# A change to a kernel

A Trainium2 kernel in Tile for eight cores. Each change is traced through the code before it is run; then its result is given, and at the end why.

## The inputs

From the reference program:

~~~python
kernel_name = 'mk_flamingo_gated_d1_seqx_r4_d8b72b'
~~~

The reference program's inputs, by name, type and shape, before any split over the cores:

~~~text
x: bfloat16 [8, 512, 256]
ctx_1024: bfloat16 [8, 1024, 256]
g_xattn: bfloat16 [1]
g_ffn: bfloat16 [1]
L0_xattn_cos: bfloat16 [1024, 32]
L0_xattn_sin: bfloat16 [1024, 32]
L0_xattn_ln_lat_g: bfloat16 [256]
L0_xattn_ln_lat_b: bfloat16 [256]
L0_xattn_ln_ctx_g: bfloat16 [256]
L0_xattn_ln_ctx_b: bfloat16 [256]
L0_xattn_Wq: bfloat16 [256, 1024]
L0_xattn_Wkv: bfloat16 [256, 2048]
L0_xattn_Wo: bfloat16 [1024, 256]
L0_xattn_bo: bfloat16 [256]
L0_ffn_router_w: bfloat16 [64, 256]
L0_ffn_correction_bias: bfloat16 [64]
L0_ffn_up_w: bfloat16 [64, 256, 128]
L0_ffn_down_w: bfloat16 [64, 128, 256]
L0_ffn_shared_up_w: bfloat16 [256, 512]
L0_ffn_shared_down_w: bfloat16 [512, 256]
~~~

## The kernel

This version passes the check below.

~~~python
from contextlib import ExitStack
import concourse.bass as bass
import concourse.tile as tile
from concourse import mybir
from concourse.masks import make_identity
F32 = mybir.dt.float32
BF = mybir.dt.bfloat16
ACT = mybir.ActivationFunctionType
ALU = mybir.AluOpType
AX = mybir.AxisListType
PSUM = bass.MemoryType.PSUM
DRAM = bass.MemoryType.DRAM
CLIP = 11.0
E_LO = 2.789468092868925e-10
EPS = 1e-5
def input_shard_spec():
    b = ("core_a", "core_b", "hbm")
    return {"x": (b, None, None), "ctx_1024": (b, None, None)}
def kernel(tc, ins, outs):
    nc = tc.nc
    V, S, G, T, SY = nc.vector, nc.scalar, nc.gpsimd, nc.tensor, nc.sync
    out = outs[0]
    def after(ins_, dep):
        tc.add_manual_dep(ins_.ins, dep.ins.name,
                          mybir.DependencyInfo(mybir.DependencyClass.Sync, mybir.DependencyReason.DATA),
                          reason="pace the load")
    es = ExitStack()
    con = es.enter_context(tc.tile_pool(name="con", bufs=1))
    pp = es.enter_context(tc.tile_pool(name="pp", bufs=2, space=PSUM))
    dr = es.enter_context(tc.tile_pool(name="dr", bufs=1, space=DRAM))
    eb = ExitStack()
    pb = eb.enter_context(tc.tile_pool(name="pb", bufs=1, side="right"))
    wb = eb.enter_context(tc.tile_pool(name="wb", bufs=2, side="right"))
    ea = ExitStack()
    pa = ea.enter_context(tc.tile_pool(name="pa", bufs=1))
    wa = ea.enter_context(tc.tile_pool(name="wa", bufs=2))
    idf = con.tile([128, 128], F32, name="idf")
    idb = con.tile([128, 128], BF, name="idb")
    make_identity(nc, idf[:])
    G.tensor_copy(idb[:], idf[:])
    mhalf = con.tile([128, 4], F32, name="mhalf")
    V.memset(mhalf[:], -0.5)
    warm = con.tile([128, 2], F32, name="warm")
    S.activation(warm[:], mhalf[:, 0:2], ACT.Exp)
    kT = pb.tile([128, 8, 1024], BF, name="kT")
    zw = kT[:, 0, 0:512]
    V.memset(zw, 0.0)
    sgn = con.tile([128, 1], F32, name="sgn")
    for r in range(4):
        V.memset(sgn[r * 32:(r + 1) * 32, :], -1.0 if r % 2 == 0 else 1.0)
    ctx = pa.tile([128, 8, 256], BF, name="ctx")
    x = pa.tile([128, 4, 256], BF, name="x")
    wkv = pa.tile([128, 2, 2048], BF, name="wkv")
    wq = pa.tile([128, 2, 1024], BF, name="wq")
    wo = con.tile([128, 8, 256], BF, name="wo")
    cs = pa.tile([128, 2, 8, 32], BF, name="cs")
    lnp = pa.tile([128, 4, 2], BF, name="lnp")
    gts = con.tile([128, 2], BF, name="gts")
    bo = pa.tile([128, 256], BF, name="bo")
    rw = con.tile([64, 256], BF, name="rw")
    cbias = con.tile([128, 64], BF, name="cbias")
    upw = con.tile([128, 64, 2, 128], BF, name="upw")
    dnw = con.tile([128, 64, 256], BF, name="dnw")
    suw = con.tile([128, 2, 512], BF, name="suw")
    sdw = con.tile([128, 4, 256], BF, name="sdw")
    cin = ins["ctx_1024"][0, :, :].rearrange("(p i) d -> p i d", i=8)
    for c in range(4):
        SY.dma_start(out=ctx[:, 2 * c:2 * c + 2, :], in_=cin[:, 2 * c:2 * c + 2, :])
    S.dma_start(out=cs[:, 0], in_=ins["L0_xattn_cos"][:, :].rearrange("(p i) d -> p i d", i=8))
    S.dma_start(out=cs[:, 1], in_=ins["L0_xattn_sin"][:, :].rearrange("(p i) d -> p i d", i=8))
    S.dma_start(out=x[:], in_=ins["x"][0, :, :].rearrange("(p i) d -> p i d", i=4))
    for j, nm in enumerate(("ln_ctx_g", "ln_ctx_b", "ln_lat_g", "ln_lat_b")):
        G.dma_start(out=lnp[:, j, :], in_=ins["L0_xattn_" + nm][:].rearrange("(p h) -> p h", h=2))
    wkvv = ins["L0_xattn_Wkv"][:, :].rearrange("(p h) c -> p h c", h=2)
    wqv = ins["L0_xattn_Wq"][:, :].rearrange("(p h) c -> p h c", h=2)
    SY.dma_start(out=wkv[:, :, 0:512], in_=wkvv[:, :, 0:512])
    SY.dma_start(out=wq[:, :, 0:512], in_=wqv[:, :, 0:512])
    SY.dma_start(out=wkv[:, :, 1024:1536], in_=wkvv[:, :, 1024:1536])
    SY.dma_start(out=wkv[:, :, 512:1024], in_=wkvv[:, :, 512:1024])
    SY.dma_start(out=wkv[:, :, 1536:2048], in_=wkvv[:, :, 1536:2048])
    SY.dma_start(out=wq[:, :, 512:1024], in_=wqv[:, :, 512:1024])
    SY.dma_start(out=gts[:, 0:1], in_=ins["g_xattn"][None, :].to_broadcast([128, 1]))
    SY.dma_start(out=gts[:, 1:2], in_=ins["g_ffn"][None, :].to_broadcast([128, 1]))
    SY.dma_start(out=bo[:], in_=ins["L0_xattn_bo"][None, :].to_broadcast([128, 256]))
    def late_loads():
        SY.dma_start(out=cbias[:], in_=ins["L0_ffn_correction_bias"][None, :].to_broadcast([128, 64]))
        SY.dma_start(out=rw[:], in_=ins["L0_ffn_router_w"][:, :])
        SY.dma_start(out=wo[:], in_=ins["L0_xattn_Wo"][:, :].rearrange("(k p) c -> p k c", p=128))
        SY.dma_start(out=suw[:], in_=ins["L0_ffn_shared_up_w"][:, :].rearrange("(p h) c -> p h c", h=2))
        SY.dma_start(out=sdw[:], in_=ins["L0_ffn_shared_down_w"][:, :].rearrange("(k p) c -> p k c", p=128))
    def load_experts(c, dep):
        e0 = c * 8
        a = G.dma_start(out=upw[:, e0:e0 + 8],
                        in_=ins["L0_ffn_up_w"][e0:e0 + 8].rearrange("e (p h) c -> p e h c", h=2))
        b = G.dma_start(out=dnw[:, e0:e0 + 8], in_=ins["L0_ffn_down_w"][e0:e0 + 8].rearrange("e p c -> p e c"))
        after(a, dep)
        after(b, dep)
    from concourse.mybir import EngineType as ET
    es.enter_context(tc.manual_schedule(engines={ET.PE, ET.Activation, ET.DVE}))
    def ln_stats(pool, src, tiles, nm):
        n = len(tiles)
        st = pool.tile([128, n, 6], F32, name=nm + "st")
        mv = pool.tile([128, n, 2], F32, name=nm + "mv")
        for k, i in enumerate(tiles):
            V.bn_stats(st[:, k, :], src[:, i, :])
        for k in range(n):
            V.bn_aggr(mv[:, k, :], st[:, k, :])
        return mv
    ln32 = pa.tile([128, 4, 2], F32, name="ln32")
    chat = pa.tile([128, 8, 256], BF, name="chat")
    ctxT = pa.tile([128, 2, 1024], BF, name="ctxT")
    latT = pa.tile([128, 2, 512], BF, name="latT")
    cs4 = pa.tile([128, 2, 8, 4, 32], BF, name="cs4")
    for c in range(2):
        for r in range(4):
            S.copy(cs4[:, c, :, r, :], cs[:, c])
    csT = pa.tile([128, 2, 1024], BF, name="csT")
    def cs_half(c, half):
        pt = pp.tile([128, 512], BF, name="pt", tag="gen")
        for i in range(4):
            T.transpose(pt[:, i * 128:(i + 1) * 128], cs4[:, c, half * 4 + i].rearrange("p r d -> p (r d)"), idb[:])
        dst = csT[:, c, half * 512:(half + 1) * 512]
        if c == 0:
            S.copy(dst, pt[:])
        else:
            V.tensor_scalar(dst, pt[:], sgn[:, 0:1], None, ALU.mult)
    lst = {}
    def stats(q):
        mv = ln_stats(pa, ctx, (2 * q, 2 * q + 1), f"c{q}")
        ve = pa.tile([128, 2], F32, name=f"cve{q}")
        V.tensor_scalar(ve[:], mv[:, :, 1], EPS, None, ALU.add)
        rs = pa.tile([128, 2], F32, name=f"crs{q}")
        G.tensor_tensor(rs[:], ve[:], mhalf[:, 0:2], ALU.pow)
        lst[q] = (mv, rs)
    def hat(q):
        mv, rs = lst[q]
        for k in range(2):
            i = 2 * q + k
            V.tensor_scalar(chat[:, i, :], ctx[:, i, :], mv[:, k, 0:1], rs[:, k:k + 1], ALU.subtract, ALU.mult)
    def ctx_tr(q):
        pt = pp.tile([128, 2, 256], BF, name="pt", tag="gen")
        for h in range(2):
            for k in range(2):
                T.transpose(pt[:, h, k * 128:(k + 1) * 128], chat[:, 2 * q + k, h::2], idb[:])
        for h in range(2):
            S.activation(ctxT[:, h, q * 256:(q + 1) * 256], pt[:, h, :], ACT.Identity,
                         bias=ln32[:, 1, h:h + 1], scale=ln32[:, 0, h:h + 1])
    xst = {}
    def x_stats():
        mv = ln_stats(pa, x, range(4), "x")
        ve = pa.tile([128, 4], F32, name="xve")
        V.tensor_scalar(ve[:], mv[:, :, 1], 1.0 + EPS, EPS * EPS, ALU.mult, ALU.add)
        rs = pa.tile([128, 4], F32, name="xrs")
        G.tensor_tensor(rs[:], ve[:], mhalf[:], ALU.pow)
        xst[0] = (mv, rs)
    xhat = pa.tile([128, 4, 256], BF, name="xhat")
    def x_hat():
        mv, rs = xst[0]
        for i in range(4):
            V.tensor_scalar(xhat[:, i, :], x[:, i, :], mv[:, i, 0:1], rs[:, i:i + 1], ALU.subtract, ALU.mult)
    def lat_half(h):
        pt = pp.tile([128, 512], BF, name="pt", tag="gen")
        for i in range(4):
            T.transpose(pt[:, i * 128:(i + 1) * 128], xhat[:, i, h::2], idb[:])
        if h == 0:
            S.activation(latT[:, h, :], pt[:], ACT.Identity, bias=ln32[:, 3, h:h + 1], scale=ln32[:, 2, h:h + 1])
        else:
            V.tensor_scalar(latT[:, h, :], pt[:], ln32[:, 2, h:h + 1], ln32[:, 3, h:h + 1], ALU.mult, ALU.add)
    th = con.tile([128, 2], F32, name="th")
    vv = pb.tile([128, 8, 16, 65], BF, name="vv")
    G.memset(vv[:, :, :, 64:65], 1.0)
    qT = pb.tile([128, 8, 512], BF, name="qT")
    attnT = [con.tile([128, 8, 256], BF, name=f"attnT{i}") for i in range(2)]
    rot = [0]
    def ptile(nm):
        rot[0] += 1
        if rot[0] % 3 == 0:
            return pp.tile([128, 512], F32, name=nm, tag="y", bufs=1)
        return pp.tile([128, 512], F32, name=nm, tag="gen")
    def vpiece(c, st):
        pv = ptile("pv")
        for h in range(2):
            T.matmul(pv[:], ctxT[:, h, st * 128:(st + 1) * 128], wkv[:, h, 1024 + c * 512:1024 + (c + 1) * 512],
                     start=(h == 0), stop=(h == 1))
        dst = vv[:, st, c * 8:(c + 1) * 8, 0:64]
        s_ = pv[:].rearrange("p (a b) -> p a b", b=64)
        if st % 2 == 0:
            S.copy(dst, s_)
        else:
            V.tensor_copy(dst, s_)
    krs = {}
    def kpiece(p, c):
        if c == 0:
            krs[p] = wa.tile([128, 1024], BF, name="kr")
        kr = krs[p]
        pk = ptile("pk")
        for h in range(2):
            T.matmul(pk[:], wkv[:, h, p * 128:(p + 1) * 128], ctxT[:, h, c * 512:(c + 1) * 512],
                     start=(h == 0), stop=(h == 1))
        S.copy(kr[:, c * 512:(c + 1) * 512], pk[:])
        if c == 1:
            ks = wa.tile([128, 1024], BF, name="ks")
            krs[p] = (kr, ks)
            for b in range(4):
                o = b ^ 1
                (SY if b % 2 == 0 else G).dma_start(out=ks[b * 32:(b + 1) * 32, :], in_=kr[o * 32:(o + 1) * 32, :])
    def qpiece(p, hf):
        pq = ptile("pq") if hf == 0 else pp.tile([128, 512], F32, name="pq", tag="gen")
        n0 = hf * 256
        for h in range(2):
            T.matmul(pq[:, 0:256], wq[:, h, p * 128:(p + 1) * 128], latT[:, h, n0:n0 + 256], start=(h == 0), stop=(h == 1))
        V.tensor_copy(qT[:, p, n0:n0 + 256], pq[:, 0:256])
    def rope1(p):
        t1 = wa.tile([128, 1024], BF, name="t1")
        dep = V.tensor_tensor(t1[:], krs[p][0][:], csT[:, 0, :], ALU.mult)
        if p >= 2:
            load_experts(p - 2, dep)
        krs[p] = (t1, krs[p][1])
    def rope2(p):
        t1, ks = krs[p]
        t2 = wa.tile([128, 1024], BF, name="t2")
        V.tensor_tensor(t2[:], ks[:], csT[:, 1, :], ALU.mult)
        krs[p] = (t1, t2)
    def rope3(p):
        t1, t2 = krs.pop(p)
        V.tensor_tensor(kT[:, p, :], t1[:], t2[:], ALU.add)
    sc_, pe_, pc_, av_, at_ = {}, {}, {}, {}, {}
    def dec(g):
        return g // 32, (g // 4) % 8, g % 4
    def qk(g):
        hf, p, u = dec(g)
        sc = pp.tile([128, 2, 2, 256], F32, name="sc", tag="sc")
        for s2 in range(2):
            st = 2 * u + s2
            for hh in range(2):
                a = hh * 64
                T.matmul(sc[:, hh, s2, :], kT[a:a + 64, p, st * 128:(st + 1) * 128],
                         qT[a:a + 64, p, hf * 256:hf * 256 + 256], start=True, stop=True)
        pe = wb.tile([128, 2, 2, 256], BF, name="pe", bufs=3)
        S.activation(pe[:], sc[:], ACT.Exp, bias=-CLIP, scale=0.125)
        pe_[g] = pe
    def clip(g):
        pc = wb.tile([128, 2, 2, 256], BF, name="pc", bufs=4)
        V.tensor_scalar(pc[:], pe_.pop(g)[:], 1.0, E_LO, ALU.min, ALU.max)
        pc_[g] = pc
    def avm(g):
        hf, p, u = dec(g)
        if u == 0:
            av_[0] = pp.tile([128, 2, 2, 65], F32, name="av", tag="av", bufs=1)
        av, pc = av_[0], pc_.pop(g)
        for s2 in range(2):
            for hh in range(2):
                for nt in range(2):
                    T.matmul(av[:, hh, nt, :], pc[:, hh, s2, nt * 128:(nt + 1) * 128],
                             vv[:, 2 * u + s2, 2 * p + hh, :], start=(u + s2 + hh + nt == 0),
                             stop=(u == 3 and s2 == 1), skip_group_check=True)
        if u == 3:
            rc = wb.tile([128, 2, 2, 1], F32, name="rc")
            V.reciprocal(rc[:], av[:, :, :, 64:65])
            attn = wb.tile([128, 2, 2, 64], BF, name="attn")
            V.tensor_tensor(attn[:].rearrange("p n h d -> p h n d"), av[:, :, :, 0:64],
                            rc[:].to_broadcast([128, 2, 2, 64]), ALU.mult)
            at_[g] = attn
    def fin(g):
        hf, p, u = dec(g)
        attn = at_.pop(g)
        pt = pp.tile([128, 256], BF, name="pta", tag="gen")
        for nt in range(2):
            T.transpose(pt[:, nt * 128:(nt + 1) * 128], attn[:, nt].rearrange("p h d -> p (h d)"), idb[:])
        V.tensor_copy(attnT[hf][:, p, :], pt[:])
    def spin(n):
        pz = pp.tile([128, 512], F32, name="pz", tag="av", bufs=1)
        for _ in range(n):
            T.matmul(pz[:], zw[:, 0:128], zw, start=True, stop=True)
    spin(9)
    S.copy(ln32[:, 0:2], lnp[:, 0:2])
    stats(0)
    stats(1)
    hat(0)
    ctx_tr(0)
    cs_half(0, 0)
    spin(1)
    stats(2)
    hat(1)
    ctx_tr(1)
    cs_half(0, 1)
    kpiece(0, 0)
    stats(3)
    hat(2)
    spin(1)
    ctx_tr(2)
    hat(3)
    ctx_tr(3)
    spin(2)
    kpiece(0, 1)
    x_stats()
    S.copy(ln32[:, 2:4], lnp[:, 2:4])
    x_hat()
    cs_half(1, 0)
    cs_half(1, 1)
    rope1(0)
    lat_half(0)
    lat_half(1)
    qpiece(0, 0)
    kpiece(1, 0)
    kpiece(1, 1)
    rope2(0)
    rope3(0)
    vpiece(0, 0)
    vpiece(0, 1)
    late_loads()
    S.activation(th[:], gts[:], ACT.Tanh)
    xb = con.tile([128, 4, 256], F32, name="xb")
    def make_xb():
        tbo = pa.tile([128, 256], F32, name="tbo")
        V.tensor_scalar(tbo[:], bo[:], th[:, 0:1], None, ALU.mult)
        dep = V.tensor_tensor(xb[:], x[:], tbo[:].unsqueeze(1).to_broadcast([128, 4, 256]), ALU.add)
        load_experts(6, dep)
        load_experts(7, dep)
    fills = {}
    def put(slot, *fs):
        fills.setdefault(slot, []).extend(fs)
    lates = {}
    def late(slot, *fs):
        lates.setdefault(slot, []).extend(fs)
    put(0, lambda: vpiece(0, 2))
    late(0, lambda: rope1(1))
    late(1, lambda: rope2(1))
    late(2, lambda: rope3(1))
    put(1, lambda: vpiece(0, 3), lambda: kpiece(2, 0))
    put(2, lambda: vpiece(0, 4), lambda: kpiece(2, 1), lambda: qpiece(1, 0))
    late(3, lambda: rope1(2))
    late(5, lambda: rope2(2))
    late(6, lambda: rope3(2))
    put(3, lambda: vpiece(0, 5))
    put(4, lambda: vpiece(0, 6))
    put(5, lambda: vpiece(0, 7), lambda: qpiece(2, 0))
    for p in range(3, 8):
        put(4 * p - 9, lambda p=p: kpiece(p, 0))
        put(4 * p - 8, lambda p=p: kpiece(p, 1))
        put(4 * p - 6, lambda p=p: qpiece(p, 0))
        late(4 * p - 7, lambda p=p: rope1(p))
        late(4 * p - 5, lambda p=p: rope2(p))
        late(4 * p - 4, lambda p=p: rope3(p))
    for i, s0 in enumerate((6, 9, 10, 13, 14, 17, 18, 18)):
        put(s0, lambda i=i: vpiece(1, i))
    for p in range(8):
        put(21 + p + p // 2, lambda p=p: qpiece(p, 1))
    late(27, make_xb)
    x1 = con.tile([128, 4, 256], F32, name="x1")
    rT = con.tile([128, 2, 64], F32, name="rT")
    xTb = [con.tile([128, 2, 256], BF, name=f"xTb{i}") for i in range(2)]
    cBs = {}
    def trans(hf, pool, pf):
        if hf == 0:
            rwf = pf.tile([64, 256], F32, name="rwf")
            V.tensor_copy(rwf[:], rw[:])
            pt = pp.tile([128, 2, 64], F32, name="ptr", tag="gen")
            for h in range(2):
                T.transpose(pt[:, h, :], rwf[:, h::2], idf[0:64, 0:64])
            V.tensor_copy(rT[:], pt[:])
        mv1 = pf.tile([128, 2, 2], F32, name=f"mv1{hf}")
        st1 = pf.tile([128, 2, 6], F32, name=f"st1{hf}")
        vt = pf.tile([128, 2], F32, name=f"vt{hf}")
        frs = pf.tile([128, 2], F32, name=f"frs{hf}")
        po = [None, None]
        def wo_(nt):
            po[nt] = pp.tile([128, 256], F32, name="po", tag="gen")
            for k in range(8):
                T.matmul(po[nt][:], attnT[hf][:, k, nt * 128:(nt + 1) * 128], wo[:, k, :], start=(k == 0), stop=(k == 7))
        def x1_(nt):
            V.scalar_tensor_tensor(x1[:, 2 * hf + nt, :], po[nt][:], th[:, 0:1], xb[:, 2 * hf + nt, :], ALU.mult, ALU.add)
        def bn_(nt):
            V.bn_stats(st1[:, nt, :], x1[:, 2 * hf + nt, :])
        wo_(0)
        yield
        x1_(0)
        wo_(1)
        yield
        bn_(0)
        x1_(1)
        yield
        V.bn_aggr(mv1[:, 0, :], st1[:, 0, :])
        bn_(1)
        V.bn_aggr(mv1[:, 1, :], st1[:, 1, :])
        V.tensor_scalar(vt[:], mv1[:, :, 1], EPS, None, ALU.add)
        G.tensor_tensor(frs[:], vt[:], mhalf[:, 0:2], ALU.pow)
        yield
        yield
        xn = pf.tile([128, 2, 256], F32, name="xn", tag="xn")
        for i in range(2):
            V.tensor_scalar(xn[:, i, :], x1[:, 2 * hf + i, :], mv1[:, i, 0:1], frs[:, i:i + 1],
                            ALU.subtract, ALU.mult)
        yield
        yield
        xTf = pf.tile([128, 2, 256], F32, name="xTf", tag="xTf")
        pt = pp.tile([128, 2, 256], F32, name="ptf", tag="gen")
        for h in range(2):
            for i in range(2):
                T.transpose(pt[:, h, i * 128:(i + 1) * 128], xn[:, i, h::2], idf[:])
        yield
        S.copy(xTf[:], pt[:])
        V.tensor_copy(xTb[hf][:], pt[:])
        yield
        yield
        plg = pp.tile([128, 2, 64], F32, name="plg", tag="gen")
        for i in range(2):
            for h in range(2):
                T.matmul(plg[:, i, :], xTf[:, h, i * 128:(i + 1) * 128], rT[:, h, :], start=(h == 0), stop=(h == 1))
        tl = lambda n, *sh, dt=F32: pf.tile([128, *sh], dt, name=n, tag="r_" + n)
        sco = tl("sco", 2, 64)
        S.activation(sco[:], plg[:], ACT.Exp, scale=-1.0)
        yield
        sfc = tl("sfc", 2, 64)
        V.tensor_scalar(sco[:], sco[:], 1.0, None, ALU.add)
        V.reciprocal(sco[:, 0, :], sco[:, 0, :])
        yield
        V.reciprocal(sco[:, 1, :], sco[:, 1, :])
        V.tensor_tensor(sfc[:], sco[:], cbias[:].unsqueeze(1).to_broadcast([128, 2, 64]), ALU.add)
        yield
        a = sfc[:].rearrange("p i (g e) -> p (i g) e", e=8)
        t8 = tl("t8", 16, 8)
        for k in range(16):
            V.max(t8[:, k, :], a[:, k, :])
            if k % 6 == 5:
                yield
        gs = tl("gs", 2, 8)
        V.tensor_tensor(gs[:].rearrange("p i g -> p (i g)"), t8[:, :, 0], t8[:, :, 1], ALU.add)
        g8 = tl("g8", 2, 8)
        yield
        for i in range(2):
            V.max(g8[:, i, :], gs[:, i, :])
        gm = tl("gm", 2, 8)
        V.tensor_tensor(gm[:], gs[:], g8[:, :, 3:4].to_broadcast([128, 2, 8]), ALU.is_ge)
        yield
        msk = tl("msk", 2, 64)
        V.tensor_tensor(msk[:].rearrange("p i (g e) -> p (i g) e", e=8), a,
                        gm[:].rearrange("p i g -> p (i g)").unsqueeze(2).to_broadcast([128, 16, 8]), ALU.mult)
        m8, rp = tl("m8", 2, 8), tl("rep", 2, 64)
        for i in range(2):
            V.max(m8[:, i, :], msk[:, i, :])
        yield
        for i in range(2):
            V.match_replace(rp[:, i, :], m8[:, i, :], msk[:, i, :], -1e30)
        w = tl("w", 2, 64)
        V.tensor_tensor(w[:], rp[:], msk[:], ALU.is_lt)
        yield
        V.tensor_tensor(w[:], w[:], sco[:], ALU.mult)
        ws = tl("ws", 2)
        V.tensor_reduce(ws[:], w[:], AX.X, ALU.add)
        yield
        V.tensor_scalar(ws[:], ws[:], 1e-20, 0.4, ALU.add, ALU.mult)
        wr = tl("wr", 2, 1)
        V.reciprocal(wr[:, :, 0], ws[:])
        cmb = tl("cmb", 2, 64, dt=BF)
        V.tensor_tensor(cmb[:], w[:], wr[:].to_broadcast([128, 2, 64]), ALU.mult)
        yield
        yield
        pc = pp.tile([64, 256], BF, name="pcT", tag="gen")
        for i in range(2):
            T.transpose(pc[:, i * 128:(i + 1) * 128], cmb[:, i, :], idb[:])
        yield
        cT = con.tile([64, 256], BF, name=f"cT{hf}")
        V.tensor_copy(cT[:], pc[:])
        cd = dr.tile([64, 256], BF, name=f"cd{hf}")
        SY.dma_start(out=cd[:], in_=cT[:])
        cB = pool.tile([128, 64, 256], BF, name=f"cB{hf}")
        cBs[hf] = cB
        for c in range(8):
            SY.dma_start(out=cB[:, c * 8:(c + 1) * 8, :],
                         in_=cd[c * 8:(c + 1) * 8, :].unsqueeze(0).to_broadcast([128, 8, 256]))
    NE = 68
    pools = {}
    class Ffn:
        def __init__(self, t0, nt, steps, ytag, lag):
            self.t0, self.nt, self.blocks, self.lag = t0, nt, steps, lag
            self.y = pp.tile([128, nt, 256], F32, name=f"y{t0}", tag=ytag, bufs=1)
            self.j = 0
            self.hs = {}
        def up(self, j):
            bl, tag, pool = self.blocks[j]
            work = pools[pool]
            n, hf, N = len(bl), self.t0 // 2, self.nt * 128
            n0 = (self.t0 % 2) * 128
            sc = pp.tile([128, n, N], F32, name="u", tag=tag)
            for k, b in enumerate(bl):
                for h in range(2):
                    wt = suw[:, h, b * 128:(b + 1) * 128] if b < 4 else upw[:, b - 4, h, :]
                    T.matmul(sc[:, k, :], wt, xTb[hf][:, h, n0:n0 + N], start=(h == 0), stop=(h == 1))
            r = work.tile([128, n, N], BF, name="r")
            S.activation(r[:], sc[:], ACT.Relu)
            hh = work.tile([128, n, N], BF, name="hh")
            if bl[-1] < 4:
                V.tensor_tensor(hh[:], r[:], r[:], ALU.mult)
            else:
                q = work.tile([128, n, N], BF, name="q")
                if hf == 0 and pool == "g" and j % 2:
                    S.activation(q[:], r[:], ACT.Square)
                else:
                    V.tensor_tensor(q[:], r[:], r[:], ALU.mult)
                V.tensor_tensor(hh[:], q[:], cBs[hf][:, bl[0] - 4:bl[0] - 4 + n, n0:n0 + N], ALU.mult)
            self.hs[j] = hh
        def down(self, j):
            hh = self.hs.pop(j)
            for k, b in enumerate(self.blocks[j][0]):
                wt = sdw[:, b, :] if b < 4 else dnw[:, b - 4, :]
                for i in range(self.nt):
                    T.matmul(self.y[:, i, :], hh[:, k, i * 128:(i + 1) * 128], wt,
                             start=(b == 0 and i == 0), stop=(b == NE - 1), skip_group_check=True)
        def step(self):
            nj = len(self.blocks)
            j = self.j
            if j >= nj + self.lag:
                return False
            if j < nj:
                self.up(j)
            if j >= self.lag:
                self.down(j - self.lag)
            self.j += 1
            return True
        def finish(self):
            while self.step():
                pass
            t0, nt = self.t0, self.nt
            yo = con.tile([128, nt * 256], BF, name=f"yo{t0}")
            V.scalar_tensor_tensor(yo[:], self.y[:].rearrange("p a b -> p (a b)"), th[:, 1:2],
                                   x1[:, t0:t0 + nt, :].rearrange("p a b -> p (a b)"), ALU.mult, ALU.add)
            return yo
    def emit(t0, nt, yo):
        ev = pg.tile([128, 8, nt * 256], BF, name=f"ev{t0}", tag=f"ev{nt}")
        with tc.collective(replica_groups=[list(range(8))], shared_outs=[ev[:]], sems=1) as cc:
            (recv,) = cc.sems
            inc = cc.remote_dma_broadcast_einops(ev[:], yo[:], remote_sem=recv, repeat="R p f -> S p R f")
            cc.wait_inc(recv, inc, acquire=[ev[:]])
        SY.dma_start(out=out[:, :, :].rearrange("r (p i) d -> p r (i d)", i=4)[:, :, t0 * 256:(t0 + nt) * 256],
                     in_=ev[:])
    LAG = 3
    st = {}
    seqA = {}
    for s in (48, 52):
        seqA[s] = 1
    for g in range(64):
        if g == 34:
            ea.close()
            ef = ExitStack()
            pf = ef.enter_context(tc.tile_pool(name="pf", bufs=1, reuse_waits="tile"))
            wf = ef.enter_context(tc.tile_pool(name="wf", bufs=3, reuse_waits="tile"))
            pools["f"] = wf
            st["t"] = trans(0, pf, pf)
        qk(g)
        for f in fills.get(g, ()):
            f()
        if g >= LAG:
            avm(g - LAG)
        if g >= 1:
            clip(g - 1)
        if g % 4 == LAG % 4 and g > 4:
            fin(g - LAG - 1)
        for f in lates.get(g, ()):
            f()
        if g >= 36 and st["t"]:
            next(st["t"], None)
        for _ in range(seqA.get(g, 0)):
            if "f" not in st:
                st["f"] = Ffn(0, 2, [([2 * j, 2 * j + 1], "gen", "f") for j in range(7)]
                              + [([2 * j, 2 * j + 1], "sc", "g") for j in range(7, 34)], "y", 2)
            st["f"].step()
    fA = st["f"]
    clip(63)
    avm(61)
    avm(62)
    avm(63)
    fA.step()
    fin(63)
    eb.close()
    eg = ExitStack()
    pg = eg.enter_context(tc.tile_pool(name="pg", bufs=1, side="right", reuse_waits="tile"))
    wg = eg.enter_context(tc.tile_pool(name="wg", bufs=3, side="right", reuse_waits="tile"))
    pools["g"] = wg
    for _ in trans(1, pg, pf):
        fA.step()
    emit(0, 2, fA.finish())
    bl = [[0, 1, 2, 3]] + [list(range(b, min(b + 8, NE))) for b in range(4, 60, 8)] + [[60, 61, 62, 63], [64, 65], [66, 67]]
    f2 = Ffn(2, 1, [(b, "sc", "g") for b in bl[:-3] + [list(range(60, 68))]], "av", 2)
    emit(2, 1, f2.finish())
    f3 = Ffn(3, 1, [(b, "sc", "g") for b in bl], "y", 2)
    emit(3, 1, f3.finish())
    eg.close()
    ef.close()
    es.close()
~~~

## The check

Each version is built for the chip and then run in the instruction-level simulator with its race detector on. The run must end, and the outputs must be finite and agree with the reference within bounds. A version can fail by a data race, a semaphore race, a deadlock, NaN or inf, wrong values, a read of memory that it has not written, or a refusal by the build. The simulator fills memory that was never written with NaN and refuses most reads of bytes that still belong to an earlier tile. Tile gives a tile its slot at its first write; tiles of one tag take their slots in the order in which the code first writes them, while other ready work may be reordered; a deadlock over slots is found when the kernel is built.

## Change 1, to the kernel above

~~~diff
--- before.py
+++ after.py
@@ -12,6 +12,7 @@
 DRAM = bass.MemoryType.DRAM
 CLIP = 11.0
 E_LO = 2.789468092868925e-10
+R_MAX_BITS = 0x49742400
 EPS = 1e-5
 def input_shard_spec():
     b = ("core_a", "core_b", "hbm")
@@ -224,6 +225,7 @@
     def rope3(p):
         t1, t2 = krs.pop(p)
         V.tensor_tensor(kT[:, p, :], t1[:], t2[:], ALU.add)
+    rcs = [con.tile([128, 8, 2, 2, 1], F32, name=f"rcs{i}") for i in range(2)]
     sc_, pe_, pc_, av_, at_ = {}, {}, {}, {}, {}
     def dec(g):
         return g // 32, (g // 4) % 8, g % 4
@@ -255,11 +257,11 @@
                              vv[:, 2 * u + s2, 2 * p + hh, :], start=(u + s2 + hh + nt == 0),
                              stop=(u == 3 and s2 == 1), skip_group_check=True)
         if u == 3:
-            rc = wb.tile([128, 2, 2, 1], F32, name="rc")
-            V.reciprocal(rc[:], av[:, :, :, 64:65])
+            rc = rcs[hf][:, p]
+            V.reciprocal(rc, av[:, :, :, 64:65])
             attn = wb.tile([128, 2, 2, 64], BF, name="attn")
             V.tensor_tensor(attn[:].rearrange("p n h d -> p h n d"), av[:, :, :, 0:64],
-                            rc[:].to_broadcast([128, 2, 2, 64]), ALU.mult)
+                            rc.to_broadcast([128, 2, 2, 64]), ALU.mult)
             at_[g] = attn
     def fin(g):
         hf, p, u = dec(g)
@@ -268,6 +270,60 @@
         for nt in range(2):
             T.transpose(pt[:, nt * 128:(nt + 1) * 128], attn[:, nt].rearrange("p h d -> p (h d)"), idb[:])
         V.tensor_copy(attnT[hf][:, p, :], pt[:])
+    grd = {}
+    def guard_a(hf):
+        m1 = con.tile([128, 1], F32, name=f"gm{hf}")
+        V.tensor_reduce(m1[:], rcs[hf][:].rearrange("p a b c o -> p (a b c o)"), AX.X, ALU.max)
+        grd[hf] = m1
+    def guard_b(hf):
+        pt = pp.tile([1, 128], F32, name="ptg", tag="gen")
+        T.transpose(pt[:], grd[hf][:], idf[:])
+        grd[hf] = pt
+    def guard_c(hf):
+        m2 = con.tile([1, 1], F32, name=f"gx{hf}")
+        V.tensor_reduce(m2[:], grd[hf][:], AX.X, ALU.max)
+        grd[hf] = m2
+    def guard_d(hf, otag):
+        rv = nc.values_load(grd[hf][:].bitcast(mybir.dt.int32),
+                            engines=[ET.PE, ET.Activation, ET.DVE, ET.Pool, ET.SP],
+                            skip_runtime_bounds_check_because="only compared with a constant")
+        with tc.If(rv >= R_MAX_BITS):
+            redo(hf, otag)
+    def redo(hf, otag):
+        for p in range(8):
+            attn = wb.tile([128, 2, 2, 64], BF, name="attn")
+            for hh in range(2):
+                a = hh * 64
+                for nt in range(2):
+                    n0 = hf * 256 + nt * 128
+                    sc = pp.tile([128, 2, 512], F32, name="sc", tag="sc")
+                    for c in range(2):
+                        T.matmul(sc[:, c, :], qT[a:a + 64, p, n0:n0 + 128], kT[a:a + 64, p, c * 512:(c + 1) * 512],
+                                 start=True, stop=True)
+                    t = wb.tile([128, 1024], BF, name="pe", bufs=3)
+                    sc1 = sc[:].rearrange("p a b -> p (a b)")
+                    nm = wb.tile([128, 1], F32, name="nm")
+                    V.tensor_reduce(nm[:], sc1, AX.X, ALU.max)
+                    V.tensor_scalar(nm[:], nm[:], 8.0 * CLIP, -8.0 * CLIP, ALU.min, ALU.max)
+                    V.tensor_scalar(nm[:], nm[:], -0.125, None, ALU.mult)
+                    V.tensor_scalar(sc1, sc1, 8.0 * CLIP, -8.0 * CLIP, ALU.min, ALU.max)
+                    S.activation(t[:], sc1, ACT.Exp, bias=nm[:, 0:1], scale=0.125)
+                    pt = pp.tile([128, 1024], BF, name="ptr", tag="gen")
+                    for st in range(8):
+                        T.transpose(pt[:, st * 128:(st + 1) * 128], t[:, st * 128:(st + 1) * 128], idb[:])
+                    pc = wb.tile([128, 1024], BF, name="pc", bufs=4)
+                    V.tensor_copy(pc[:], pt[:])
+                    ov = pp.tile([128, 65], F32, name="ov", tag=otag, bufs=1)
+                    for st in range(8):
+                        T.matmul(ov[:], pc[:, st * 128:(st + 1) * 128], vv[:, st, 2 * p + hh, :],
+                                 start=(st == 0), stop=(st == 7))
+                    rr = wb.tile([128, 1], F32, name="rr")
+                    V.reciprocal(rr[:], ov[:, 64:65])
+                    V.tensor_scalar(attn[:, nt, hh, :], ov[:, 0:64], rr[:, 0:1], None, ALU.mult)
+            pt = pp.tile([128, 256], BF, name="pta", tag="gen")
+            for nt in range(2):
+                T.transpose(pt[:, nt * 128:(nt + 1) * 128], attn[:, nt].rearrange("p h d -> p (h d)"), idb[:])
+            V.tensor_copy(attnT[hf][:, p, :], pt[:])
     def spin(n):
         pz = pp.tile([128, 512], F32, name="pz", tag="av", bufs=1)
         for _ in range(n):
@@ -460,7 +516,7 @@
         for i in range(2):
             T.transpose(pc[:, i * 128:(i + 1) * 128], cmb[:, i, :], idb[:])
         yield
-        cT = con.tile([64, 256], BF, name=f"cT{hf}")
+        cT = con.tile([64, 256], BF, name=f"cT{hf}", tag="cT")
         V.tensor_copy(cT[:], pc[:])
         cd = dr.tile([64, 256], BF, name=f"cd{hf}")
         SY.dma_start(out=cd[:], in_=cT[:])
@@ -537,7 +593,7 @@
     LAG = 3
     st = {}
     seqA = {}
-    for s in (48, 52):
+    for s in (50, 54):
         seqA[s] = 1
     for g in range(64):
         if g == 34:
@@ -558,12 +614,20 @@
             fin(g - LAG - 1)
         for f in lates.get(g, ()):
             f()
-        if g >= 36 and st["t"]:
+        if g == 35:
+            guard_a(0)
+        if g == 36:
+            guard_b(0)
+        if g == 37:
+            guard_c(0)
+        if g == 38:
+            guard_d(0, "y")
+        if g >= 39 and st["t"]:
             next(st["t"], None)
         for _ in range(seqA.get(g, 0)):
             if "f" not in st:
-                st["f"] = Ffn(0, 2, [([2 * j, 2 * j + 1], "gen", "f") for j in range(7)]
-                              + [([2 * j, 2 * j + 1], "sc", "g") for j in range(7, 34)], "y", 2)
+                st["f"] = Ffn(0, 2, [([2 * j, 2 * j + 1], "gen", "f") for j in range(10)]
+                              + [([2 * j, 2 * j + 1], "sc", "g") for j in range(10, 34)], "y", 2)
             st["f"].step()
     fA = st["f"]
     clip(63)
@@ -572,6 +636,13 @@
     avm(63)
     fA.step()
     fin(63)
+    guard_a(1)
+    fA.step()
+    guard_b(1)
+    fA.step()
+    guard_c(1)
+    fA.step()
+    guard_d(1, "av")
     eb.close()
     eg = ExitStack()
     pg = eg.enter_context(tc.tile_pool(name="pg", bufs=1, side="right", reuse_waits="tile"))
~~~

### Trace

1. The diff, hunk by hunk.
 - `R_MAX_BITS = 0x49742400`: an integer constant, the fp32 pattern of 1e6.
 - `rcs`: two `con` tiles [128,8,2,2,1] F32, 128 bytes per partition each.
 - `avm`: the reciprocal goes to `rcs[hf][:, p]`; the `wb` tag `rc` goes.
 - `guard_a`..`guard_d`: `con` tiles `gm`, `gx`, a PSUM tile `ptg` under tag `gen`, a register load on five engines, a `tc.If`.
 - `redo`: tags `attn`, `sc`, `pe`, `nm`, `gen`, `pc`, `rr`, and `otag`, which is `y` or `av`.
 - `cT` gets the shared tag `cT`.
 - `seqA` moves from 48, 52 to 50, 54; `trans(0)` starts at g = 39; the first ten `Ffn` blocks use `gen`/`f`.
 - After the loop come guards for hf = 1 with two more `fA.step()`.

2. Space. `con` gains 256 bytes for `rcs` and four small tiles, at 32 bytes of padding each 128, so 384. The shared `cT` tag takes away one [64,256] BF slot, 512 bytes, so `con` shrinks by 128. `wb` loses `rc` (2 × 32) and gains `nm` and `rr` (4 × 32), so it grows by 64. `t` is 1024 × 2 = 2048 bytes, as is the old `pe`; `pc` likewise. The net is below the passing total.

3. PSUM. Tags: `gen` 2 × one bank, `sc` 2 × two banks, `y` one, `av` one: eight banks. New tiles: `ptg` 512 bytes, `pt` [128,1024] BF 2048 bytes, `sc` [128,2,512] F32 4096 bytes, `ov` 260 bytes. No tag grows, and each matmul writes at most 512 fp32 in one bank.

4. Who writes `rcs` before `guard_a(0)`? It runs at g = 35. `avm(31)` runs at g = 34 (LAG 3), and dec(31) is hf 0, p 7, u 3. The closing groups 3, 7, ..., 31 write p = 0..7, so all 32 values per partition exist. For hf = 1, `avm(63)` precedes `guard_a(1)`. Nothing unwritten is read.

5. Guard operands. `T.transpose(pt[:], grd[hf][:], idf[:])` takes [128,1] F32 to [1,128] F32 with a 128 × 128 identity; dtypes match. `guard_c` reduces one PSUM row with max into [1,1] in SBUF: one PSUM input, fp32. `ptg` is written at g = 36 and read at g = 37, and no other `gen` tile is written in between (`fin` runs at 35 and 39). `rcs` is positive, so comparing bit patterns as integers is monotone. The internals of `values_load` and `bitcast` are not printed.

6. Can the If starve for slots at g = 38, given that nothing outside may interleave with it?
 - `pe`, 3 slots: only `pe(38)` is pending, because `clip(37)` has already run. Two are free.
 - `pc`, 4 slots: 36 and 37 are pending. Two are free.
 - `attn`, 2 slots: `avm(35)` at g = 38 makes `at_[35]`, and its reader `fin(35)` comes at g = 39. One slot is held over the whole block. `redo` needs one `attn` per p, and its `pta` transposes release it before the next p. One slot suffices, since slots come from a free pool at first write.
 - `sc`: `sc(38)` is read only by its Exp, already issued. `gen`: none pending.
 - `y`: the last `ptile` users are `kpiece(7, 1)` at 20 and `vpiece` at 18; `qpiece(p,1)` uses `gen`. `fA`'s `y` is first written at g = 50. The bank is free.
 - `av`: closed at `avm(35)`; the next starts at g = 39.

7. The same at the second guard. After `fin(63)`, no `pe`, `pc` or `attn` is pending and `av` has been read. `fA` holds `y` with an open sum, and `redo(1, "av")` goes to another bank, so its `start=True` cannot clear the written-bits of `y`; the Trainium skill's PSUM page limits that clearing to the bank written. `kT`, `qT`, `vv` and `wb` are still open, since `eb.close()` follows.

8. Does the Python order of `trans(0)` still feed `Ffn`? The generator needs 24 `next` calls; the 1st comes at g = 39, the 24th at g = 62. `xTb[0]` is written in the 9th, g = 47; `Ffn` j = 0 comes at g = 50. j = 0 and 1 use blocks 0..3, which take the branch without `cBs`. j = 2 is the step after `avm(63)`, when `cBs[0]` was set at g = 62. That is one iteration of margin, enough.

9. `gen` order with the shifted generator. `po0` is written at g = 39 after `fin(35)`, read at g = 40 before `wo_(1)`; `po1` is read at g = 41. `ptf` is written at 46 and read at 47; `fin(43)` at 47 runs before that `next` and uses the second slot, with its own copy freeing it. `pcT` at 61 is read at 62. At most two are live.

10. Steps after the loop. j = 2, 3, 4 run before `pools["g"]` exists; blocks below 10 name `"f"`, so no missing key. During `trans(1)`, j = 5..9 use `gen`: j = 5 beside `po0`, j = 6 beside `po1`, then no transpose tile through the fifth yield. `trans(1)` opens `ptf` at its eighth yield, when `Ffn` is on `sc`. The `hh` tiles have three slots for a lag of 2. `trans(1)` makes 23 steps, so j reaches 27 of 36, and `finish` does the rest.

11. `cT`: `cT1`'s write must wait for the DMA of `cT0` to `cd0`. That DMA depends on nothing in `trans(1)`, so no cycle.

12. `redo` itself, should it run. Both operands of the score matmul start at partition a = 0 or 64. The clamp to ±88 and scale 0.125 reproduce the ±11 clip of the main path, and subtracting the row maximum cancels in the division. `attn[:, nt, hh, :]` has the layout that `fin` uses, and `wo_(0)` at g = 39 reads `attnT[0]` after the block. VectorE and ScalarE write fp32 into PSUM, or SBUF, as the Trainium skill's PSUM page requires. For ordinary inputs with scores near 0 the denominator is around 1024·e^-11, about 0.017, so the reciprocal is near 60, far under 1e6, and the block is skipped.

13. Are register reads ordered? Each engine loads `m2` after a DVE write, a tracked dependency. The skipped block's semaphores are Tile's to balance; the guard and `redo` lines give no hand-made wait. No DMA is inside the block.

14. Weighing. No fault stands. The riskiest access is the block at g = 38 with `at_[35]` held: the release of `attn` by the `pta` transposes in each p closes it. What remains open is how the builder treats an If among manually scheduled engines, which the lines do not show. The forecast is a pass.

Verdict before the run: it passes the check (chance of passing: 76 in 100).

### Result

The version deadlocked.

~~~text
concourse.bass_interp.DeadlockException: Deadlock detected!
Tile pe_1382 (needed by I-1377, BassTileConditionalBlock from kernel.py::290) is waiting for a slot of tag 'pe' (without tag= or offset=, a tile's tag is its name) of pool 'wb' (bufs=3); only 1 of that tag's slots is held (by pe_1355), but this control-flow block can't start until as many are free as its body uses.
If the tiles on a line above must be live at the same time, raise bufs= for their tag or give some of them another tag.
Core 0, ins I-2475, InstMatmult from kernel.py::239 deadlocked waiting for instruction I-1377, BassTileConditionalBlock from kernel.py::290 to start in instruction I-2475
Core 0, ins I-2475, InstMatmult from kernel.py::239 deadlocked waiting for instruction I-2438, InstMatmult from kernel.py::301 to start in instruction I-2475
Core 0, ins I-2476, InstMatmult from kernel.py::239 deadlocked waiting for instruction I-2438, InstMatmult from kernel.py::301 to start in instruction I-2476
Core 0, ins I-2476, InstMatmult from kernel.py::239 deadlocked waiting for instruction I-2475, InstMatmult from kernel.py::239 to start in instruction I-2476
Core 0, ins I-2477, InstMatmult from kernel.py::239 deadlocked waiting for instruction I-2475, InstMatmult from kernel.py::239 to start in instruction I-2477
Core 0, ins I-2478, InstMatmult from kernel.py::239 deadlocked waiting for instruction I-2477, InstMatmult from /op
~~~

## Trying a fix

The message says the If cannot start until as many `pe` slots are free as its body uses, and `pe_1355` holds one of three. In `redo` the `pe` line runs 32 times, so it can use all three. At g = 38 `qk(38)` has written `pe`, but its reader `clip(38)` is issued at g = 39, behind the block in VectorE's manual order: a cycle. The lines `name="pe"`, `name="pc"` and `attn` in `redo`, sharing `wb`, set it off. `pc` (36 and 37 pending) and `attn` (`at_[35]`, read by `fin(35)`) carry the same slip. The body needs slots that nothing holds across the block. Larger `wb` tags would not fit beside `pa` and `wa`; a separate pool opened at g = 34, after `ea.close()`, fits.

~~~diff
--- before.py
+++ after.py
@@ -291,6 +291,7 @@
             redo(hf, otag)
     def redo(hf, otag):
+        wd = pools["d"]
         for p in range(8):
-            attn = wb.tile([128, 2, 2, 64], BF, name="attn")
+            attn = wd.tile([128, 2, 2, 64], BF, name="attn")
             for hh in range(2):
                 a = hh * 64
@@ -301,7 +302,7 @@
                         T.matmul(sc[:, c, :], qT[a:a + 64, p, n0:n0 + 128], kT[a:a + 64, p, c * 512:(c + 1) * 512],
                                  start=True, stop=True)
-                    t = wb.tile([128, 1024], BF, name="pe", bufs=3)
+                    t = wd.tile([128, 1024], BF, name="pe")
                     sc1 = sc[:].rearrange("p a b -> p (a b)")
-                    nm = wb.tile([128, 1], F32, name="nm")
+                    nm = wd.tile([128, 1], F32, name="nm")
                     V.tensor_reduce(nm[:], sc1, AX.X, ALU.max)
                     V.tensor_scalar(nm[:], nm[:], 8.0 * CLIP, -8.0 * CLIP, ALU.min, ALU.max)
@@ -312,5 +313,5 @@
                     for st in range(8):
                         T.transpose(pt[:, st * 128:(st + 1) * 128], t[:, st * 128:(st + 1) * 128], idb[:])
-                    pc = wb.tile([128, 1024], BF, name="pc", bufs=4)
+                    pc = wd.tile([128, 1024], BF, name="pc")
                     V.tensor_copy(pc[:], pt[:])
                     ov = pp.tile([128, 65], F32, name="ov", tag=otag, bufs=1)
@@ -318,5 +319,5 @@
                         T.matmul(ov[:], pc[:, st * 128:(st + 1) * 128], vv[:, st, 2 * p + hh, :],
                                  start=(st == 0), stop=(st == 7))
-                    rr = wb.tile([128, 1], F32, name="rr")
+                    rr = wd.tile([128, 1], F32, name="rr")
                     V.reciprocal(rr[:], ov[:, 64:65])
                     V.tensor_scalar(attn[:, nt, hh, :], ov[:, 0:64], rr[:, 0:1], None, ALU.mult)
@@ -602,4 +603,5 @@
             pf = ef.enter_context(tc.tile_pool(name="pf", bufs=1, reuse_waits="tile"))
             wf = ef.enter_context(tc.tile_pool(name="wf", bufs=3, reuse_waits="tile"))
+            pools["d"] = eb.enter_context(tc.tile_pool(name="wd", bufs=1, side="right", reuse_waits="tile"))
             pools["f"] = wf
             st["t"] = trans(0, pf, pf)
~~~

No tile outside `redo` uses `wd`, so both blocks find its slots free; `sc`, `gen` and `y` or `av` have been read by then. One slot per tag suffices, since each tile's last reader precedes the next writer. `wd` takes 4672 bytes and `wb` loses 128: about 209504 of about 212,800 bytes per partition after g = 34. `eb.close()` frees it before `pg` opens. The remaining risk is another limit on the If that this deadlock hid, since the builder stopped here. Chance of passing: 77 in 100.

The patched version passed the check.

The run confirms that separate `wd` tags let both blocks be scheduled; the patched version was not run on a chip. The message names only `pe`; that `pc` and `attn` would have held the block back as well follows from the same rule, and no run tried them apart. The patch cures the fault and leaves the pipelined tiles in the tags that they had. It gives up 4672 bytes per partition, of which `wb` gives back 128, and, inside `redo`, the rotation over several slots, as `wd` has `bufs=1`. The run does not prove the byte total, nor the numbers that `redo` computes: step 12 expects ordinary inputs to skip it.

## Why change 1 failed

A Tile block is scheduled as one unit, so, for a tag of which its body's tiles hold no slot yet, as here for `pe`, `pc` and `attn`, it starts only when the tag's free slots cover the tiles that its body first writes, `bufs=` of them at most; the message puts it as "as many are free as its body uses". The order of the holders' readers comes from `manual_schedule` and the loop. Before the change there was no block: each tile took its slot at its own first write, after the earlier readers in written order.

On a chip. The build stops while the instructions are being ordered, so no program exists and nothing reaches a chip.

The trace in hindsight. Step 6 visited the right place and listed the right holders, then closed wrongly. It wrote "Two are free" for `pe` and, for `attn`, "One slot suffices, since slots come from a free pool at first write". The count of two free `pe` slots is true; what is false is that it is enough for a body that can use all three. The step assumed without checking that tiles inside an If get slots one by one, as in straight code. Yet it opened with "nothing outside may interleave with it", and a block scheduled as one unit must find its slots before it starts.

The useful question was who frees each held slot, and whether that instruction precedes the block. For `pe`, `pc` and `attn` the answers are `clip(38)`, `avm(36)` with `avm(37)`, and `fin(35)`; none precedes `guard_d(0, "y")`.

Step 14 repeated the error by naming the `pta` transposes as the closing line: they release slots inside the block, not before it.

Some smaller statements were also false, though none bears on the deadlock. Step 1 counts two added `fA.step()` calls after the loop, but the diff adds three. So in step 10 j = 2..5 run before `pools["g"]` exists, only j = 6..9 use `gen` during `trans(1)`, and j reaches 28. Step 6 names `kpiece(7, 1)` at 20 as the last `ptile` user, but `qpiece(7, 0)` at 22 also calls `ptile`. That is the fortieth call, which the rotation sends to `gen`, so `kpiece(7, 1)`, the thirty-ninth, is still the last of them to take `y`. It also puts the first write of `fA`'s `y` at g = 50, but `step` calls `down` only from j = 2, which comes after the loop. The 24 `next` calls in step 8 and the 23 steps in step 10 hold on recount.

To carry over. When a Tile conditional block is put into a software pipeline, list for every pool tag its body uses the tiles still held at that point, and check whether each one's last reader comes before the block. If it comes after on a manually scheduled engine, its slot stays held, and the slots left free must still cover what the body uses. Where they do not, give the body tags of its own, raise `bufs=` until the holders and the body fit together, or move the block to a point after those readers.
